# A change to a kernel

A Trainium2 kernel in raw Bass. Each change is traced through the code before it is run; then its result is given, and at the end why.

## The inputs

From the reference program:

~~~python
kernel_name = 'mk_prb_d1_jaxref_r4_421ae0'
_drawn_inputs = setup_inputs
def setup_inputs(seed: int=0):
    np.random.seed(seed)
    _w = jnp.asarray
    def _L0_attn_setup():
        import jax, jax.numpy as jnp
        import numpy as np
        D_MODEL = 256
        N_HEADS = 16
        HEAD_DIM = D_MODEL // N_HEADS
        BUCKET = 64
        key = jax.random.key(seed)
        k1, k2, k3 = jax.random.split(key, 3)
        B, T = (4, 1024)
        x = jax.random.normal(k1, (B, T, D_MODEL), dtype=jnp.float32)
        W_qkv = jax.random.normal(k2, (3 * D_MODEL, D_MODEL), dtype=jnp.float32) * D_MODEL ** (-0.5)
        W_out = jax.random.normal(k3, (D_MODEL, D_MODEL), dtype=jnp.float32) * D_MODEL ** (-0.5)
        return {'x': x, 'W_qkv': W_qkv, 'W_out': W_out}
    _L0_attn_in = _L0_attn_setup()
    def _L0_ffn_setup():
        import jax, jax.numpy as jnp
        import numpy as np
        BLOCK = 16
        _GRID = jnp.array([0.0, 0.5, 1.0, 1.5, 2.0, 3.0, 4.0, 6.0], dtype=jnp.float32)
        _MID = jnp.array([0.25, 0.75, 1.25, 1.75, 2.5, 3.5, 5.0], dtype=jnp.float32)
        def fp4_quant_dequant(x):
            shape = x.shape
            xb = x.reshape(shape[:-1] + (shape[-1] // BLOCK, BLOCK))
            scale = jnp.max(jnp.abs(xb), axis=-1, keepdims=True) / 6.0
            scale = jnp.maximum(scale, jnp.float32(1e-12))
            xn = xb / scale
            idx = jnp.searchsorted(_MID, jnp.abs(xn))
            q = _GRID[idx] * jnp.sign(xn) * scale
            return q.reshape(shape)
        def fp4_linear(x, w):
            xq = fp4_quant_dequant(x)
            wq = fp4_quant_dequant(w)
            return jnp.einsum('bsk,nk->bsn', xq, wq)
        key = jax.random.key(seed)
        k1, k2, k3, k4 = jax.random.split(key, 4)
        H, I = (256, 704)
        x = jax.random.normal(k1, (4, 1024, H), dtype=jnp.float32)
        w_gate = jax.random.normal(k2, (I, H), dtype=jnp.float32) * 0.02
        w_up = jax.random.normal(k3, (I, H), dtype=jnp.float32) * 0.02
        w_down = jax.random.normal(k4, (H, I), dtype=jnp.float32) * 0.02
        return {'x': x, 'w_gate': w_gate, 'w_up': w_up, 'w_down': w_down}
    _L0_ffn_in = _L0_ffn_setup()
    _d = {'L0_attn_x': _L0_attn_in['x'], 'L0_attn_W_qkv': _L0_attn_in['W_qkv'], 'L0_attn_W_out': _L0_attn_in['W_out'], 'L0_ffn_w_gate': _L0_ffn_in['w_gate'], 'L0_ffn_w_up': _L0_ffn_in['w_up'], 'L0_ffn_w_down': _L0_ffn_in['w_down']}
    _x0 = _d['L0_attn_x']
    _d['L0_attn_x'] = jax.random.normal(jax.random.fold_in(jax.random.key(seed), 1), (8, 2048, 256), dtype=_x0.dtype)
    del _x0
    return _d
def setup_inputs(seed=0):
    import zlib
    import numpy as np
    out = dict(_drawn_inputs(seed))
    spreads = {}
    factors = {}
    for name, (base, spread) in spreads.items():
        noise = np.random.default_rng([zlib.crc32(name.encode()), seed]).standard_normal(out[name].shape)
        drawn = base * np.exp(spread * noise) if base else spread * noise
        out[name] = jnp.asarray(drawn.astype(out[name].dtype))
    for name, factor in factors.items():
        out[name] = (out[name] * factor).astype(out[name].dtype)
    return out
~~~

## The kernel

This version passes the check below. Parts that the changes do not touch are left out, as marked.

~~~python
import concourse.bass as bass
from concourse import mybir
from contextlib import ExitStack
def linear_attention_fp4_ffn_block(nc, x, wqkv_t, wout_t, wgate, wup, wdown, out):
    fp32, fp16, bf16, i32, u16 = mybir.dt.float32, mybir.dt.float16, mybir.dt.bfloat16, mybir.dt.int32, mybir.dt.uint16
    ALU = mybir.AluOpType
    ACT = mybir.ActivationFunctionType
    AX = mybir.AxisListType
    ABSMAX = bass.bass_isa.ReduceOp.absmax
    P = 128
    NTOK, D = x.shape
    NT = NTOK // P
    NP = NT // 2
    HEADS, HD = 16, 16
    BUCKET = 64
    SEQ = 2048
    SEQ_TILES = SEQ // BUCKET
    KC = D // P
    HG = 2
    HH = HEADS // (2 * HG)
    VW = HH * HD
    CW = VW + HH
    SW = CW + HH
    F = wgate.shape[0]
    FH = F // 2
    BL = 16
    XB, FB = D // BL, F // BL
    HT = 2 * F // P
    FC = F // P
    FR = F - FC * P
    WR = 8
    WP = F // WR
    XS = 2.0 ** 11
    EPS = 1e-5
    SIX = 1.0 / 6.0
    TINY = 1e-12
    MSQ = float((0.185 * 2.0 ** 22) ** 0.5)
    MROUND = 563.0 * 8192.0 + 4096.0
    SIX_TIE = SIX * (1.0 + 2.5 * 2.0 ** -23)
    TIE = 1.0 - 2.0 ** -22
# ... lines 41 to 47 stand in the diff
        def sb(name, shape, dt=fp32):
            return ctx.enter_context(nc.sbuf_tensor(name, shape, dt))
        def pb(name):
            return ctx.enter_context(nc.psum_tensor(name, [P, 512], fp32))
        def sem(name):
            return ctx.enter_context(nc.semaphore(name))
        raw_qkv = sb("raw_qkv", [P, KC, 3 * D])
        raw_out = sb("raw_out", [P, KC, D])
        raw_gate = sb("raw_gate", [WP, WR, D])
        raw_up = sb("raw_up", [WP, WR, D])
        raw_down = sb("raw_down", [P, KC, F])
        w_qkv = sb("w_qkv", [P, 2, KC, 3 * D], fp16)
        w_out = sb("w_out", [P, 2, KC, D], fp16)
        w_gate = sb("w_gate", [P, 2, KC, F], fp16)
        w_up = sb("w_up", [P, 2, KC, F], fp16)
        w_down_cat = sb("w_down_cat", [P, HT, D], fp16)
# ... lines 64 to 69 left out
        q_cols = sb("q_cols", [P, KC, 3 * F], fp16)
# ... lines 71 to 82 left out
        ident16 = sb("ident16", [P, P], fp16)
# ... lines 84 to 89 left out
        xring = sb("xring", [P, XCH, 2, D])
# ... lines 91 to 118 left out
        xq_s = sb("xq_s", [P, 2, 2, D], fp16)
        xqt = sb("xqt", [P, 2, 2, D], fp16)
# ... lines 121 to 132 left out
        hq_s = q_flat[:, 0:4 * F].rearrange("p (t k) -> p t k", t=2)
        hqt = q_flat[:, 4 * F:4 * F + 2 * HT * P].rearrange("p (t m k) -> p t m k", t=2, k=P)
# ... lines 135 to 142 left out
        tr16 = trp[:, 0:2 * P].bitcast(fp16)
# ... lines 144 to 167 left out
        qkv_done = sem("qkv_done")
        q_max = sem("q_max")
        q_shift = sem("q_shift")
        q_exp = sem("q_exp")
        kv_done = sem("kv_done")
        qt_tr = sem("qt_tr")
        qt_done = sem("qt_done")
        ctx_done = sem("ctx_done")
        snap_done = sem("snap_done")
        num_done = sem("num_done")
        att_step = sem("att_step")
        att_tr = sem("att_tr")
        att_split = sem("att_split")
# ... lines 181 to 194 stand in the diff
        o_step = sem("o_step")
        x_dram = x.rearrange("(q s n t p) d -> q n s p t d", s=2, t=2, p=BUCKET, n=SEQ_TILES // 2)
        out_dram = out.rearrange("(q s n t p) d -> q n s p t d", s=2, t=2, p=BUCKET, n=SEQ_TILES // 2)
        def after(t, per=1, nth=None):
            nth = per if nth is None else nth
            if isinstance(t, int):
                return 0 if t < 0 else NT * per if t >= NT else t * per + nth
            return t * per + nth
        def begun(t):
            return not isinstance(t, int) or t >= 0
        def is_tile(t):
            return not isinstance(t, int) or 0 <= t < NT
        def pairs_of(ap):
            return ap.rearrange("p (o b i) -> p o b i", o=1, i=1).broadcast_to([P, BL // 2, ap.shape[1], 2])
        def twice(ap):
            return ap.rearrange("p (b i) -> p b i", i=1).broadcast_to([P, ap.shape[1], 2])
        def over_pairs(ap):
            return ap.rearrange("p (o c) -> p o c", o=1).broadcast_to([P, BL // 2, ap.shape[1]])
        block = ctx.enter_context(nc.Block())
        @block.sync
        def _(sp):
            step_rows = WP // (BL // 2)
            for done, dst, src in ((w_in[0], raw_gate, wgate), (w_in[1], raw_up, wup)):
                rows = src.rearrange("(o i p b) k -> o p b i k", i=2, p=step_rows, b=WR // 2)
                for o in range(BL // 2):
                    sp.dma_start(dst[o * step_rows:(o + 1) * step_rows, :, :].rearrange("p (b i) k -> p b i k", i=2),
                                 rows[o]).then_inc(done, 16)
            for done, dst, src in ((w_in[2], raw_down, wdown.rearrange("(c p) k -> p c k", p=P)),
                                   (w_in[3], raw_qkv, wqkv_t.rearrange("(c p) n -> p c n", p=P)),
                                   (w_in[4], raw_out, wout_t.rearrange("(c p) n -> p c n", p=P))):
                sp.dma_start(dst[:, :, :], src).then_inc(done, 16)
            SP_N = SEQ_TILES // 2
            halves = [slice(s * BUCKET, (s + 1) * BUCKET) for s in range(2)]
            def load(q, n):
# ... lines 229 to 261 stand in the diff
            nc.gpsimd.memset(ident32[:, :], 0.0).then_inc(pool_zero, 1)
            nc.gpsimd.memset(mask[:, :, :], 1.0).then_inc(pool_zero, 1)
            nc.gpsimd.memset(neg_half[:, :], -0.5).then_inc(pool_zero, 1)
            nc.gpsimd.memset(zeros16[:, :], 0.0).then_inc(pool_zero, 1)
            nc.gpsimd.memset(vaug[:, :, :, :, :, :], 0.0).then_inc(pool_zero, 1)
            nc.gpsimd.memset(var_mul[:, :], 1.0 / D * XS ** -2).then_inc(pool_zero, 1)
            nc.gpsimd.memset(var_add[:, :], EPS * XS ** -2).then_inc(pool_zero, 1)
            pool.wait_ge(pool_zero, 7)
            nc.gpsimd.affine_select(out=ident32[:, :], in_=ident32[:, :], compare_op=ALU.not_equal, fill=1.0,
                                    base=0, pattern=[[-1, P]], channel_multiplier=1).then_inc(pool_zero, 1)
            for i, (cols, pat) in enumerate(((mask[:, :, 0:VW].rearrange("p f (h e) -> p f h e", e=HD), [[-VW, 2], [-HD, HH], [0, HD]]),
                                             (mask[:, :, VW:CW], [[-VW, 2], [-HD, HH]]))):
                nc.gpsimd.affine_select(out=cols, in_=cols, compare_op=ALU.is_ge, fill=0.0, base=0,
                                        pattern=pat, channel_multiplier=1).then_inc(pool_zero, 1)
                pool.wait_ge(pool_zero, 9 + 2 * i)
                nc.gpsimd.affine_select(out=cols, in_=cols, compare_op=ALU.is_ge, fill=0.0, base=HD - 1,
                                        pattern=[[-step, n] for step, n in pat], channel_multiplier=-1).then_inc(pool_zero, 1)
            pool.wait_ge(pool_zero, 12)
            nc.gpsimd.tensor_copy(ident16[:, :], ident32[:, :]).then_inc(consts, 1)
# ... lines 281 to 284 left out
            nc.gpsimd.tensor_tensor(minus16[:, :], zeros16[:, 0:P], ident16[:, :], ALU.subtract).then_inc(minus_ready, 1)
# ... lines 286 to 290 left out
            def rstd_of(t, par):
# ... lines 292 to 294 left out
                if begun(t - 2):
# ... lines 296 to 308 left out
            def step(n, d):
                k, par, odd = 2 * n + d, d, 1 - d
# ... lines 311 to 313 left out
            for n, (w, dst) in enumerate(((raw_qkv, w_qkv), (raw_out, w_out))):
# ... lines 315 to 328 left out
            with pool.Fori(2, NP - 2) as n:
                for d in range(2):
                    step(n, d)
            for n in range(NP - 2, NP + 2):
# ... lines 333 to 335 left out
        def _(act):
# ... lines 337 to 339 left out
            def high_rows(m):
                act.wait_ge(mat_step[m], 9)
                nc.scalar.activation(q_rows[0:WP, m, 0, :].rearrange("p (x b i) -> p x b i", i=2, b=XB),
                                     mat_mid[m][:, :].rearrange("p (x i b) -> p x b i", i=2, b=XB), ACT.Copy).then_inc(mat_hi[m], 1)
            def copy_rows(m):
                for part in range(2):
                    for c in range(KC):
# ... lines 347 to 349 left out
                        nc.scalar.activation((w_gate, w_up)[m][:, part, c, :].rearrange("k (p r) -> k r p", r=WR),
                                             src.rearrange("k (r p) -> k r p", r=WR), ACT.Copy).then_inc(prep_ev, 1)
            def mean_waits(n, d):
# ... lines 353 to 356 left out
                if begun(t - 1):
                    act.wait_ge(squares_done, after(t - 1))
                if begun(t - 2):
                    act.wait_ge(rstd_step, after(t - 2, 4))
            def mean_of(n, d):
# ... lines 362 to 364 left out
                nc.scalar.activation(scratch[:, :], xring[:, (n + d // 2) % XCH, d % 2, :], ACT.Copy, scale=-1.0 / D,
# ... lines 366 to 370 left out
            def squares_of(n, d):
# ... lines 372 to 374 left out
                nc.scalar.activation(scratch[:, :], xring[:, (n + d // 2) % XCH, d % 2, :], ACT.Square,
                                     bias=neg_mean[:, d % 2, :], accum_out=squares[:, d % 2, :])\
                    .then_inc(squares_done, 1)
            def normalise_waits(t):
# ... lines 379 to 381 left out
                if begun(t - 2):
                    act.wait_ge(xnt_tr, after(t - 2))
                if begun(t - 2):
                    act.wait_ge(xq_step, after(t - 2, 8, 6))
            def normalise(n, d):
                if not is_tile(2 * n + d):
                    return
                nc.scalar.activation(xn[:, d % 2, :], xring[:, (n + d // 2) % XCH, d % 2, :], ACT.Identity,
                                     bias=shift[:, d % 2, :], scale=rstd[:, d % 2, :]).then_inc(xn_done, 1)
            def split_xnt(t, par, part):
                if not is_tile(t):
                    return
                act.wait_ge((xnt_tr, xnt_less)[part], after(t))
                if part == 0 and begun(t - 2):
                    act.wait_ge(qkv_done, after(t - 2))
                nc.scalar.activation(xnt[:, par, part, :], tr32, ACT.Copy).then_inc(xnt_split, 1)
            def exp_k(t, par):
# ... lines 399 to 404 left out
                for s in range(2):
                    rows = slice(s * BUCKET, (s + 1) * BUCKET)
                    nc.scalar.activation(vaug[rows, par, :, :, s, 0:VW].rearrange("p g f e -> p (g f) e"),
                                         kv[rows, D:2 * D].rearrange("p (o e) -> p o e", e=VW), ACT.Copy,
                                         scale=2.0 ** -19).then_inc(kv_done, 1)
            def exp_q(t, par):
# ... lines 411 to 413 left out
                if begun(t - 2):
                    act.wait_ge(qt_tr, after(t - 2))
                nc.scalar.activation(qexp[:, par, :], qsh[:, par, :], ACT.Exp, scale=c_q[:, :]).then_inc(q_exp, 1)
            def copy_qt(t, par):
                if not is_tile(t):
                    return
                act.wait_ge(qt_tr, after(t))
                if begun(t - 2):
                    act.wait_ge(num_done, after(t - 2))
                nc.scalar.activation(qt[:, par, :], tr32, ACT.Copy).then_inc(qt_done, 1)
            def split_att(t, par, part):
                if not is_tile(t):
                    return
                act.wait_ge((att_tr, att_less)[part], after(t))
# ... lines 428 to 441 stand in the diff
                act.wait_ge(gu_done, after(t, 2, half + 1))
                if begun(t - 1):
# ... lines 444 to 478 stand in the diff
            step(-2, 0)
            step(-2, 1)
            for n, (w, dst) in enumerate(((raw_qkv, w_qkv), (raw_out, w_out))):
                act.wait_ge(factors, 8)
                nc.scalar.activation(dst[:, 0, :, :], w[:, :, :], ACT.Copy, scale=wscale[:, n:n + 1]).then_inc(proj_hi, 1)
                nc.scalar.activation(w[:, :, :], w[:, :, :], ACT.Copy, scale=wscale[:, n:n + 1]).then_inc(proj_hi, 1)
            step(-1, 0)
            high_rows(0)
            magic_w(2)
            copy_rows(0)
            high_rows(1)
            act.wait_ge(factors, 11)
            step(-1, 1)
            copy_rows(1)
            for i, (dst, parts) in enumerate(((w_down_cat[:, 0:4, :], P), (w_down_cat[:, 4:8, :], P),
# ... lines 494 to 497 left out
                nc.scalar.activation(dst, src.rearrange("k (m n) -> k m n", n=D), ACT.Copy).then_inc(prep_ev, 1)
# ... lines 499 to 501 left out
            with act.Fori(2, NP - 2) as n:
                for d in range(2):
                    step(n, d)
            for n in range(NP - 2, NP + 2):
# ... lines 506 to 508 left out
        def _(dve):
# ... lines 510 to 559 left out
            def shift_q(t, par):
# ... lines 561 to 563 left out
                if begun(t - 2):
# ... lines 565 to 569 left out
            def snapshot(t):
# ... lines 571 to 573 left out
                if begun(t - 1):
# ... lines 575 to 579 left out
            def attention(t, par, part):
# ... lines 581 to 583 left out
                if part == 0:
                    dve.wait_ge(num_done, after(t))
                    if begun(t - 1):
# ... lines 587 to 595 left out
                if part == 3:
                    dve.wait_ge(att_step, after(t, 4, 3))
                    if begun(t - 2):
# ... lines 599 to 603 left out
            def gate_h(t, half, par):
# ... lines 605 to 607 left out
                if begun(t - 1):
# ... lines 609 to 612 left out
            def times_up(t, half, par):
# ... lines 614 to 616 left out
                if begun(t - 2):
                    dve.wait_ge(hq_step, after(t - 2, 14, 8))
                nc.vector.tensor_tensor(h[:, par, half * FH:(half + 1) * FH], ga[:, half, :],
                                        unit[(par + half) % 2][1][:, 0:FH], ALU.mult).then_inc(h_done, 1)
            def block_max_h(t, par):
# ... lines 622 to 624 left out
                nc.vector.tensor_reduce(hblk[:, 0, :], h[:, par, :].rearrange("p (o b i) -> p b o i", b=FB, i=2), AX.XY, ALU.max,
                                        apply_absolute_value=True).then_inc(hq_step, 1)
            def block_max_x(t, par):
# ... lines 628 to 630 left out
                nc.vector.tensor_reduce(xblk[:, 0, :], xn[:, par, :].rearrange("p (b j) -> p b j", j=BL), AX.X, ALU.max,
                                        apply_absolute_value=True).then_inc(xq_step, 1)
            def block_scales(t, par, u, upar):
                do_h, do_x = is_tile(t), is_tile(u)
                if do_x:
                    dve.wait_ge(xq_step, after(u, 8, 1))
                    nc.vector.tensor_scalar(xblk[:, 1, :], xblk[:, 0, :], SIX_TIE * 2.0 ** 11, XS * TINY * 2.0 ** 11, ALU.mult, ALU.max)\
                        .then_inc(xq_step, 1)
                if do_h:
                    dve.wait_ge(hq_step, after(t, 14, 1))
                    nc.vector.tensor_scalar(hblk[:, 1, :], hblk[:, 0, :], SIX_TIE, h_floor[:, :], ALU.mult, ALU.max)\
                        .then_inc(hq_step, 1)
                if do_x:
                    dve.wait_ge(xq_step, after(u, 8, 2))
                    nc.vector.reciprocal(xblk[:, 2, :], xblk[:, 1, :]).then_inc(xq_step, 1)
                if do_h:
                    dve.wait_ge(hq_step, after(t, 14, 2))
                    nc.vector.tensor_reduce(hrow[:, 0, :], hblk[:, 1, :], AX.X, ALU.max).then_inc(hq_step, 1)
                if do_h:
                    nc.vector.reciprocal(hblk[:, 2, :], hblk[:, 1, :]).then_inc(hq_step, 1)
                    dve.wait_ge(hq_step, after(t, 14, 3))
                    nc.vector.tensor_scalar(hrow[:, 1, :], hrow[:, 0, :], 2.0 ** -23, None, ALU.mult)\
                        .then_inc(hq_step, 1)
                if do_x:
                    nc.vector.tensor_copy(xs_hi[:, :].rearrange("p (b i) -> p b i", i=2), twice(xblk[:, 1, :])).then_inc(xq_step, 1)
                if do_h:
                    dve.wait_ge(hq_step, after(t, 14, 5))
                    nc.vector.reciprocal(hrow[:, 2, :], hrow[:, 1, :]).then_inc(hq_step, 1)
                if do_x:
                    dve.wait_ge(xq_step, after(u, 8, 4))
                    nc.vector.tensor_tensor(xs_lo[:, :].rearrange("p (b i) -> p b i", i=2), twice(xblk[:, 1, :]),
                                            xs_hi[:, :].rearrange("p (b i) -> p b i", i=2), ALU.subtract).then_inc(xq_step, 1)
                if do_h:
                    dve.wait_ge(hq_step, after(t, 14, 6))
                    nc.vector.tensor_scalar(hs_hi[:, :].rearrange("p (b i) -> p b i", i=2), twice(hblk[:, 1, :]), hrow[:, 2, :], None, ALU.mult)\
                        .then_inc(hq_step, 1)
            def over_scales_h(t, par):
                if not is_tile(t):
                    return
                dve.wait_ge(hq_step, after(t, 14, 4))
                if begun(t - 1):
                    dve.wait_ge(hq_step, after(t - 1, 14, 9))
                rows = lambda ap: ap.rearrange("p (o b i) -> p o b i", b=FB, i=2)
                nc.vector.tensor_tensor(rows(hv[:, :]), rows(h[:, par, :]), pairs_of(hblk[:, 2, :]), ALU.mult)\
                    .then_inc(hq_step, 1)
            def over_scales_x(t, par):
                if not is_tile(t):
                    return
                dve.wait_ge(xq_step, after(t, 8, 3))
                if begun(t - 1):
                    dve.wait_ge(xq_round, after(t - 1, 3, 1))
                nc.vector.tensor_tensor(xv[:, :].rearrange("p (o b i) -> p o b i", b=XB, i=2),
                                        xn[:, par, :].rearrange("p (b o i) -> p o b i", b=XB, i=2),
                                        pairs_of(xblk[:, 2, :]), ALU.mult).then_inc(xq_step, 1)
            def round_h(t, part):
                if not is_tile(t):
                    return
                if part == 0:
                    dve.wait_ge(hq_step, after(t, 14, 8))
                    nc.vector.tensor_scalar(hw[:, :], hv[:, :].bitcast(u16)[:, 1:2 * F:2], 1, None, ALU.bitwise_or)\
                        .then_inc(hq_step, 1)
                if part == 1:
                    dve.wait_ge(hq_step, after(t, 14, 9))
                    nc.vector.tensor_scalar(hu[:, :], hw[:, :].bitcast(bf16), 2.0 ** -14, None, ALU.mult)\
                        .then_inc(hq_step, 1)
                if part == 2:
                    dve.wait_ge(hq_step, after(t, 14, 10))
                    if begun(t - 1):
                        dve.wait_ge(hq_step, after(t - 1, 14))
                    nc.vector.tensor_scalar(hq[:, :], hu[:, :].bitcast(u16), GRID16, -GRID16, ALU.add, ALU.add)\
                        .then_inc(hq_step, 1)
            def round_x(t, part):
                if not is_tile(t):
                    return
                if part == 0:
                    dve.wait_ge(xq_step, after(t, 8, 6))
                    nc.vector.tensor_scalar(xw[:, :], xv[:, :].bitcast(u16)[:, 1:2 * D:2], 1, None, ALU.bitwise_or)\
                        .then_inc(xq_round, 1)
                if part == 1:
                    dve.wait_ge(xq_round, after(t, 3, 1))
                    nc.vector.tensor_scalar(xu[:, :], xw[:, :].bitcast(bf16), 2.0 ** -3, None, ALU.mult)\
                        .then_inc(xq_round, 1)
                if part == 2:
                    dve.wait_ge(xq_round, after(t, 3, 2))
                    if begun(t - 1):
                        dve.wait_ge(xq_step, after(t - 1, 8))
                    nc.vector.tensor_scalar(xq[:, :], xu[:, :].bitcast(u16), GRID16, -GRID16, ALU.add, ALU.add)\
                        .then_inc(xq_round, 1)
            def scale_h(t, par, part):
                if not is_tile(t):
                    return
# ... lines 722 to 728 stand in the diff
                if not is_tile(t):
                    return
                rows = lambda ap: ap.rearrange("p (o c) -> p o c", c=2 * XB)
# ... lines 732 to 738 stand in the diff
                    .then_inc(xq_step, 1)
            def row_factor(t, par):
                if not is_tile(t):
                    return
                dve.wait_ge(hq_step, after(t, 14, 7))
                nc.vector.scalar_tensor_tensor(hs_lo[:, :].rearrange("p (b i) -> p b i", i=2), twice(hblk[:, 1, :]), hrow[:, 2, :],
                                               hs_hi[:, :].rearrange("p (b i) -> p b i", i=2), ALU.mult,
                                               ALU.subtract).then_inc(hq_step, 1)
                if begun(t - 2):
                    dve.wait_ge(o_step, after(t - 2, 2))
                nc.vector.tensor_scalar(c_row[:, par, :], hrow[:, 1, :], c_d[:, :], None, ALU.mult)\
                    .then_inc(c_row_done, 1)
            def add_up(n, d, part):
                t = 2 * n + d
                if not is_tile(t):
                    return
                here = xring[:, (n + d // 2) % XCH, d % 2, :]
                if part == 0:
                    dve.wait_ge(proj_done, after(t))
                    if begun(t - 2):
                        dve.wait_ge(o_step, after(t - 2, 2))
                    nc.vector.scalar_tensor_tensor(osum[:, d % 2, :], attp, c_o[:, :], here, ALU.mult, ALU.add)\
                        .then_inc(o_step, 1)
                else:
                    dve.wait_ge(o_step, after(t, 2, 1))
                    dve.wait_ge(c_row_done, after(t))
                    nc.vector.scalar_tensor_tensor(here, downp, c_row[:, d % 2, :], osum[:, d % 2, :], ALU.mult,
# ... lines 766 to 773 stand in the diff
                over_scales_h(k - 1, odd)
                shift_q(k + 1, odd)
                add_up(n, d - 3, 0)
                round_h(k - 1, 0)
                over_scales_x(k + 2, par)
                round_h(k - 1, 1)
                add_up(n, d - 3, 1)
                round_h(k - 1, 2)
                gate_h(k, 0, par)
                row_factor(k - 1, odd)
                round_x(k + 2, 0)
                times_up(k, 0, par)
                round_x(k + 2, 1)
                attention(k, par, 0)
                scale_h(k - 1, odd, 0)
                scale_h(k - 1, odd, 1)
# ... lines 790 to 847 left out
            down = [mat_mid[2][:, c * F:(c + 1) * F].rearrange("p (o i b) -> p o b i", i=2, b=FB) for c in range(KC)]
            cols = lambda c, i: q_cols[:, c, i * F:(i + 1) * F].rearrange("p (o b i) -> p o b i", i=2, b=FB)
            for i in range(2):
                for c in range(KC):
                    nc.vector.tensor_copy(cols(c, i), down[c]).then_inc(mat_hi[2], 1)
            dve.wait_ge(mat_hi[2], KC)
            for c in range(KC):
# ... lines 855 to 859 left out
            with dve.Fori(2, NP - 2) as n:
                for d in range(2):
                    step(n, d)
            for n in range(NP - 2, NP + 2):
# ... lines 864 to 866 left out
        def _(pe):
            pe.wait_ge(consts, 7)
            pe.wait_ge(minus_ready, 1)
            def clear_context():
                nc.tensor.matmul(ctxp[:, 0:2 * HG * CW], zeros16[:, 0:P], zeros16[:, :], start=True, stop=True,
                                 skip_group_check=True).then_inc(ctx_done, 1)
            def three_passes(outs, stat_hi, stat_lo, hi, lo, first, last):
                for o, m in zip(outs, hi):
                    nc.tensor.matmul(o, stat_hi, m, start=first, stop=False)
                for o, m in zip(outs, lo):
                    nc.tensor.matmul(o, stat_hi, m, start=False, stop=False)
                for o, m in zip(outs, hi):
                    end = nc.tensor.matmul(o, stat_lo, m, start=False, stop=last)
                return end
            def transpose_xn(t, par):
# ... lines 882 to 893 stand in the diff
                last.then_inc(xnt_tr, 1)
            def less_xn(t, par):
                if not is_tile(t):
                    return
                pe.wait_ge(xnt_split, after(t, 2, 1))
                nc.tensor.matmul(tr32, minus16[:, :], xnt[:, par, 0, :], start=False, stop=True, skip_group_check=True)\
                    .then_inc(xnt_less, 1)
            def project_qkv(t, par):
                if not is_tile(t):
                    return
                pe.wait_ge(xnt_split, after(t, 2))
                if begun(t - 2):
                    pe.wait_ge(h_done, after(t - 2, 2, 1))
                outs = (unit[par][0][:, :], unit[par][1][:, 0:D])
                for c in range(KC):
                    hi, lo = ((w_qkv[:, s, c, D:3 * D], w_qkv[:, s, c, 0:D]) for s in range(2))
                    last = three_passes(outs, xnt[:, par, 0, c * P:(c + 1) * P], xnt[:, par, 1, c * P:(c + 1) * P],
                                        hi, lo, c == 0, c == KC - 1)
                last.then_inc(qkv_done, 1)
            def transpose_q(t, par):
                if not is_tile(t):
# ... lines 915 to 922 stand in the diff
                last.then_inc(qt_tr, 1)
            def bucket(t, par, clears):
                if not is_tile(t):
                    return
                pe.wait_ge(snap_done, after(t))
                pe.wait_ge(qt_done, after(t))
                if begun(t - 1):
                    pe.wait_ge(att_step, after(t - 1, 4))
                for g in range(HG):
                    for s in range(2):
                        rows = slice(s * BUCKET, (s + 1) * BUCKET)
                        last = nc.tensor.matmul(nump[rows, g * 2 * SW:(g + 1) * 2 * SW],
                                                qt[:, par, g * P + s * BUCKET:g * P + (s + 1) * BUCKET],
                                                snap[:, g, s, :, :].rearrange("p f c -> p (f c)"), start=True, stop=True)
                last.then_inc(num_done, 1)
                if clears:
                    clear_context()
                    return
                pe.wait_ge(kv_done, after(t, 3))
                for g in range(HG):
                    for f in range(2):
                        last = nc.tensor.matmul(ctxp[f * VW:(f + 1) * VW, g * 2 * CW:(g + 1) * 2 * CW],
                                                kexp[:, par, g * P + f * VW:g * P + (f + 1) * VW],
                                                vaug[:, par, g, f, :, :].rearrange("p s c -> p (s c)"),
                                                start=False, stop=False, skip_group_check=True)
                last.then_inc(ctx_done, 1)
            def transpose_att(t, par):
# ... lines 950 to 958 stand in the diff
                last.then_inc(att_tr, 1)
            def less_att(t, par):
                if not is_tile(t):
                    return
# ... lines 963 to 982 stand in the diff
                elif 0 in chunks:
                    pe.wait_ge(q_shift, after(t + 1))
                    pe.wait_ge(kv_done, after(t + 1, 3))
                cols = slice(half * FH, (half + 1) * FH)
                for c in chunks:
                    hi, lo = ((w_gate[:, s, c, cols], w_up[:, s, c, cols]) for s in range(2))
                    last = three_passes((gate[:, 0:FH], up[:, 0:FH]), xqt[:, par, 0, c * P:(c + 1) * P],
# ... lines 990 to 1011 stand in the diff
                pe.wait_ge(att_split, after(t, 2))
                if begun(t - 1):
                    pe.wait_ge(o_step, after(t - 1, 2))
                for c in range(KC):
                    three_passes((attp,), att_t[:, par, 0, c * P:(c + 1) * P], att_t[:, par, 1, c * P:(c + 1) * P],
                                 (w_out[:, 0, c, :],), (w_out[:, 1, c, :],), c == 0, c == KC - 1)
# ... lines 1018 to 1024 stand in the diff
                        nc.tensor.matmul(downp, hqt[:, par, m, :], w_down_lo[:, m, :], start=False, stop=False)
                nc.tensor.matmul(downp, hqt[0:FR, par, FC, :], w_down_lo[0:FR, FC, :], start=False, stop=True)\
# ... lines 1027 to 1048 stand in the diff
            step(-2, 1)
            step(-1, 0)
            for n in range(2):
                if n == 1:
                    pe.wait_ge(proj_lo, 1)
                    step(-1, 1)
                for part in range(2):
                    pe.wait_ge((mat_hi, mat_lo)[part][n], 1)
                    for c in range(KC):
                        i = n * 4 + part * 2 + c
                        if i > 3:
                            pe.wait_ge(prep_ev, i - 3)
                        bank = prep_banks[i % 4][:, :].bitcast(fp16)
                        for r in range(WR):
                            last = nc.tensor.transpose(bank[:, r * WP:(r + 1) * WP],
                                                       q_rows[0:WP, n, part, r * D + c * P:r * D + (c + 1) * P],
                                                       ident16[0:WP, 0:WP])
                        last.then_inc(prep_tr, 1)
            pe.wait_ge(mat_hi[2], 2 * KC)
            lo0 = 2 * F
            for i, starts in enumerate(([m * P for m in range(0, 4)], [m * P for m in range(4, 8)],
                                        [m * P for m in range(8, 11)], [lo0 + m * P for m in range(0, 4)],
                                        [lo0 + 4 * P], [lo0 + 5 * P])):
                if i == 3:
                    pe.wait_ge(mat_lo[2], KC)
# ... lines 1074 to 1076 left out
                for m, at in enumerate(starts):
                    for c in range(KC):
                        last = nc.tensor.transpose(bank[0:width, m * D + c * P:m * D + (c + 1) * P],
                                                   q_cols[:, c, at:at + width], ident16[:, :])
                last.then_inc(prep_tr, 1)
            pe.wait_ge(proj_lo, 2)
            pe.wait_ge(prep_ev, 14)
            seq_pairs = SEQ_TILES // 2
# ... lines 1085 to 1087 left out
            with pe.Fori(2, seq_pairs - 1) as n:
                for d in range(2):
                    step(n, d)
            with pe.Fori(1, NT // SEQ_TILES) as s:
                for d in range(2):
                    step(s * seq_pairs - 1, d, ends=(d == 1))
                with pe.Fori(0, seq_pairs - 1) as m:
                    for d in range(2):
                        step(s * seq_pairs + m, d)
            for n in range(NP - 1, NP + 1):
                for d in range(2):
                    step(n, d)
def kernel(L0_attn_x, L0_attn_W_qkv, L0_attn_W_out, L0_ffn_w_gate, L0_ffn_w_up, L0_ffn_w_down):
# ... lines 1101 to 1103 left out
    B, T, D = L0_attn_x.shape
# ... lines 1105 to 1125 left out
~~~

## The check

Each version is built for the chip and then run in the instruction-level simulator with its race detector on. The run must end, and the outputs must be finite and agree with the reference within bounds. A version can fail by a data race, a semaphore race, a deadlock, NaN or inf, wrong values, a read of memory that it has not written, or a refusal by the build. The simulator fills memory that was never written with NaN and refuses most reads of bytes that still belong to an earlier tile. The race detector takes semaphore waits and drains, with what follows from them, as order. Queue order serves between TensorE's matmuls and transposes, except in the row-tile case below; on another engine it does not order a compute instruction's write after an earlier compute instruction's read, whatever the distance. It also counts as data races, when nothing orders them, two engines on one PSUM bank and 32-partition quadrant, reads included; two matmuls from different row tiles of one tiling mode into one bank and quadrant; and two Pool instructions in which different Q7 cores both read or both write the same 16 partitions, the cores being counted from each operand's start partition. A wait on an engine's compute instruction covers its earlier compute instructions. Most reads of SBUF or PSUM bytes last written under another tensor's name are refused, padding included.

## Change 1, to the kernel above

~~~diff
--- before.py
+++ after.py
@@ -41,7 +41,8 @@
     UNTIE = 1.0 - 2.5 * 2.0 ** -23
     GRID16 = 1.5 * 2.0 ** 32
     XCH = 8
-    STORE_LAG = 4
+    STORE_LAG = 3
+    LOAD_LEAD = 4
     MATRICES = (("gate", WP, WR * D), ("up", WP, WR * D), ("down", P, KC * F))
     ctx = ExitStack()
     with ctx:
@@ -181,14 +182,13 @@
         att_less = sem("att_less")
         xq_step = sem("xq_step")
         xq_round = sem("xq_round")
-        xq_tr = sem("xq_tr")
         xqt_done = sem("xqt_done")
         gu_done = sem("gu_done")
         tanh_done = sem("tanh_done")
         ga_done = sem("ga_done")
         h_done = sem("h_done")
         hq_step = sem("hq_step")
-        hq_tr = sem("hq_tr")
+        sp_turn = sem("sp_turn")
         hqt_done = sem("hqt_done")
         c_row_done = sem("c_row_done")
         proj_done = sem("proj_done")
@@ -229,33 +229,74 @@
                 i = q * SP_N + n
                 if not isinstance(i, int) or i >= 1:
                     sp.wait_ge(x_in, i * 32)
+                sp.sem_inc(sp_turn, 1)
                 if not isinstance(i, int) or i >= XCH:
                     sp.wait_ge(x_out, (i - XCH + 1) * 32)
+                sp.sem_inc(sp_turn, 1)
                 for s in range(2):
                     sp.dma_start(xring[halves[s], n % XCH, :, :], x_dram[q, n, s]).then_inc(x_in, 16)
             def store(q, n):
                 i = q * SP_N + n
                 if not isinstance(i, int) or i >= 1:
                     sp.wait_ge(x_out, i * 32)
+                sp.sem_inc(sp_turn, 1)
                 sp.wait_ge(o_step, (i + 1) * 4)
+                sp.sem_inc(sp_turn, 1)
                 for s in range(2):
                     sp.dma_start(out_dram[q, n, s], xring[halves[s], n % XCH, :, :]).then_inc(x_out, 16)
-            for n in range(XCH):
+            def turn_xq(t, par):
+                if not is_tile(t):
+                    return
+                sp.wait_ge(xq_step, after(t, 8))
+                sp.sem_inc(sp_turn, 1)
+                if begun(t - 2):
+                    sp.wait_ge(gu_done, after(t - 2, 2))
+                sp.sem_inc(sp_turn, 1)
+                sp.dma_start_transpose(xqt[:, par, :, :].rearrange("p s (c k) -> p (s c) k", k=P),
+                                       xq_s[:, par, :, :].rearrange("p s k -> p (s k)")).then_inc(xqt_done, 16)
+            def turn_h(t, par):
+                if not is_tile(t):
+                    return
+                sp.wait_ge(hq_step, after(t, 14))
+                sp.sem_inc(sp_turn, 1)
+                if begun(t - 2):
+                    sp.wait_ge(proj_done, after(t - 2))
+                sp.sem_inc(sp_turn, 1)
+                sp.dma_start_transpose(hqt[:, par, :, :], hq_s[:, par, :]).then_inc(hqt_done, 16)
+            def turn(i):
+                for d in range(2):
+                    turn_xq(2 * i + d + 1, 1 - d)
+                    turn_h(2 * i + d - 1, 1 - d)
+            def pair(q, n, loads=True, stores=True):
+                turn(q * SP_N + n)
+                if loads:
+                    load(*((q, n + LOAD_LEAD) if not isinstance(n, int) or n + LOAD_LEAD < SP_N else (q + 1, n + LOAD_LEAD - SP_N)))
+                if stores:
+                    store(*((q, n - STORE_LAG) if not isinstance(n, int) or n >= STORE_LAG else (q - 1, n - STORE_LAG + SP_N)))
+            last = NT // SEQ_TILES - 1
+            for n in range(LOAD_LEAD):
                 load(0, n)
-                if n >= STORE_LAG:
-                    store(0, n - STORE_LAG)
-            with sp.Fori(XCH, SP_N) as n:
-                load(0, n)
-                store(0, n - STORE_LAG)
-            with sp.Fori(1, NT // SEQ_TILES) as q:
+            turn(-1)
+            for n in range(STORE_LAG):
+                pair(0, n, stores=False)
+            for n in range(STORE_LAG, 2 * LOAD_LEAD):
+                pair(0, n)
+            with sp.Fori(2 * LOAD_LEAD, SP_N - LOAD_LEAD) as n:
+                pair(0, n)
+            with sp.Fori(1, last) as q:
+                for n in range(SP_N - LOAD_LEAD, SP_N):
+                    pair(q - 1, n)
                 for n in range(STORE_LAG):
-                    load(q, n)
-                    store(q - 1, SP_N - STORE_LAG + n)
-                with sp.Fori(STORE_LAG, SP_N) as n:
-                    load(q, n)
-                    store(q, n - STORE_LAG)
+                    pair(q, n)
+                with sp.Fori(STORE_LAG, SP_N - LOAD_LEAD) as n:
+                    pair(q, n)
+            for n in range(SP_N - LOAD_LEAD, SP_N):
+                pair(last - 1, n)
+            for n in range(SP_N):
+                pair(last, n, loads=(n < SP_N - LOAD_LEAD))
+            turn(NP)
             for n in range(SP_N - STORE_LAG, SP_N):
-                store(NT // SEQ_TILES - 1, n)
+                store(last, n)
             sp.wait_ge(x_out, NP * 32)
         @block.gpsimd
         def _(pool):
@@ -428,14 +469,6 @@
                 if part == 0 and begun(t - 2):
                     act.wait_ge(proj_done, after(t - 2))
                 nc.scalar.activation(att_t[:, par, part, :], tr32, ACT.Copy).then_inc(att_split, 1)
-            def copy_xqt(t, par):
-                if not is_tile(t):
-                    return
-                act.wait_ge(xq_tr, after(t))
-                if begun(t - 2):
-                    act.wait_ge(gu_done, after(t - 2, 2))
-                nc.scalar.activation(xqt[:, par, :, :], tr16.rearrange("p (s k) -> p s k", s=2), ACT.Copy)\
-                    .then_inc(xqt_done, 1)
             def tanh_gate(t, half, par):
                 if not is_tile(t):
                     return
@@ -444,35 +477,22 @@
                     act.wait_ge(ga_done, after(t - 1, 2, half + 1))
                 nc.scalar.activation(th[:, half, :], unit[(par + half) % 2][0][:, 0:FH], ACT.Tanh, scale=c_g[:, :])\
                     .then_inc(tanh_done, 1)
-            def copy_hqt(t, par, fill):
-                if not is_tile(t):
-                    return
-                m0, m1 = 4 * fill, min(4 * fill + 4, HT)
-                act.wait_ge(hq_tr, after(t, 3, fill + 1))
-                if begun(t - 2):
-                    act.wait_ge(proj_done, after(t - 2))
-                nc.scalar.activation(hqt[:, par, m0:m1, :], tr16[:, 0:(m1 - m0) * P]
-                                     .rearrange("p (m k) -> p m k", k=P), ACT.Copy).then_inc(hqt_done, 1)
             def step(n, d):
                 k, par, odd = 2 * n + d, d, 1 - d
-                copy_hqt(k - 2, par, 0)
                 split_att(k - 1, odd, 0)
                 exp_k(k + 1, odd)
                 split_att(k - 1, odd, 1)
-                copy_hqt(k - 2, par, 1)
-                copy_hqt(k - 2, par, 2)
                 exp_q(k + 1, odd)
                 tanh_gate(k, 0, par)
                 split_xnt(k + 2, par, 0)
                 normalise_waits(k + 3)
                 mean_waits(n, d + 4)
+                split_xnt(k + 2, par, 1)
                 tanh_gate(k, 1, par)
-                split_xnt(k + 2, par, 1)
-                copy_qt(k + 1, odd)
                 normalise(n, d + 3)
                 mean_of(n, d + 4)
                 squares_wait(k + 4)
-                copy_xqt(k + 1, odd)
+                copy_qt(k + 1, odd)
                 squares_of(n, d + 4)
             magic_w(0)
             magic_w(1)
@@ -722,7 +742,7 @@
                 rows = lambda ap: ap.rearrange("p (o c) -> p o c", c=2 * FB)
                 dve.wait_ge(hq_step, after(t, 14, 12))
                 if begun(t - 2):
-                    dve.wait_ge(hq_tr, after(t - 2, 3))
+                    dve.wait_ge(hqt_done, after(t - 2) * 16)
                 nc.vector.tensor_tensor(rows(hq_s[:, par, part * F:(part + 1) * F]), rows(hq[:, :].bitcast(fp16)),
                                         over_pairs((hs_hi, hs_lo)[part][:, :]), ALU.mult).then_inc(hq_step, 1)
             def scale_x(t, par):
@@ -732,7 +752,7 @@
                 dve.wait_ge(xq_round, after(t, 3))
                 dve.wait_ge(xq_step, after(t, 8, 5))
                 if begun(t - 2):
-                    dve.wait_ge(xq_tr, after(t - 2))
+                    dve.wait_ge(xqt_done, after(t - 2) * 16)
                 nc.vector.tensor_tensor(rows(xq_s[:, par, 0, :]), rows(xq[:, :].bitcast(fp16)), over_pairs(xs_hi[:, :]), ALU.mult)\
                     .then_inc(xq_step, 1)
                 nc.vector.tensor_tensor(rows(xq_s[:, par, 1, :]), rows(xq[:, :].bitcast(fp16)), over_pairs(xs_lo[:, :]), ALU.mult)\
@@ -766,8 +786,8 @@
                                                    ALU.add).then_inc(o_step, 1)
             def step(n, d):
                 k, par, odd = 2 * n + d, d, 1 - d
+                scale_x(k + 1, odd)
                 block_max_x(k + 2, par)
-                scale_x(k + 1, odd)
                 block_max_h(k - 1, odd)
                 block_scales(k - 1, odd, k + 2, par)
                 max_q(k + 1, odd)
@@ -882,12 +902,12 @@
                 if not is_tile(t):
                     return
                 pe.wait_ge(xn_done, after(t))
-                if begun(t - 4):
-                    pe.wait_ge(hqt_done, after(t - 4, 3))
+                if begun(t - 3):
+                    pe.wait_ge(att_split, after(t - 3, 2))
+                elif begun(t - 2):
+                    pe.wait_ge(qt_done, after(t - 2))
                 elif t > 0:
                     pe.wait_ge(xnt_split, after(t - 1, 2))
-                    pe.wait_ge(xqt_done, after(t - 2))
-                    pe.wait_ge(att_split, after(t - 3, 2))
                 for c in range(KC):
                     last = nc.tensor.matmul(tr32[:, c * P:(c + 1) * P], xn[:, par, c * P:(c + 1) * P], ident32[:, :],
                                             start=(c == 0), stop=False, is_transpose=True, skip_group_check=True)
@@ -915,8 +935,8 @@
                     return
                 pe.wait_ge(q_exp, after(t))
                 pe.wait_ge(xnt_split, after(t + 1, 2))
-                if begun(t - 3):
-                    pe.wait_ge(hqt_done, after(t - 3, 3))
+                if begun(t - 2):
+                    pe.wait_ge(att_split, after(t - 2, 2))
                 for c in range(KC):
                     last = nc.tensor.transpose(tr32[:, c * P:(c + 1) * P], qexp[:, par, c * P:(c + 1) * P],
                                                ident32[:, :])
@@ -950,9 +970,7 @@
                 if not is_tile(t):
                     return
                 pe.wait_ge(att_step, after(t, 4))
-                if begun(t - 1):
-                    pe.wait_ge(hqt_done, after(t - 1, 3, 1))
-                pe.wait_ge(xqt_done, after(t + 1))
+                pe.wait_ge(qt_done, after(t + 1))
                 for c in range(KC):
                     last = nc.tensor.matmul(tr32[:, c * P:(c + 1) * P], att[:, par, c * P:(c + 1) * P], ident32[:, :],
                                             start=(c == 0), stop=False, is_transpose=True, skip_group_check=True)
@@ -963,20 +981,11 @@
                 pe.wait_ge(att_split, after(t, 2, 1))
                 nc.tensor.matmul(tr32, minus16[:, :], att_t[:, par, 0, :], start=False, stop=True, skip_group_check=True)\
                     .then_inc(att_less, 1)
-            def transpose_xq(t, par):
-                if not is_tile(t):
-                    return
-                pe.wait_ge(xq_step, after(t, 8))
-                pe.wait_ge(qt_done, after(t))
-                for i in range(2 * KC):
-                    last = nc.tensor.transpose(tr16[:, i * P:(i + 1) * P],
-                                               xq_s[:, par, i // KC, (i % KC) * P:(i % KC + 1) * P], ident16[:, :])
-                last.then_inc(xq_tr, 1)
             def gate_up(t, half, par, chunks=range(KC)):
                 if not is_tile(t):
                     return
                 gate, up = unit[(par + half) % 2]
-                pe.wait_ge(xqt_done, after(t))
+                pe.wait_ge(xqt_done, after(t) * 16)
                 if half == 0:
                     if begun(t - 1) and 0 in chunks:
                         pe.wait_ge(h_done, after(t - 1, 2))
@@ -990,22 +999,6 @@
                                         xqt[:, par, 1, c * P:(c + 1) * P], hi, lo, c == 0, c == KC - 1)
                 if KC - 1 in chunks:
                     last.then_inc(gu_done, 1)
-            def transpose_h(t, par, fill):
-                if not is_tile(t):
-                    return
-                pe.wait_ge(hq_step, after(t, 14))
-                if fill == 0:
-                    pe.wait_ge(xqt_done, after(t + 2))
-                    if begun(t - 1):
-                        pe.wait_ge(hqt_done, after(t - 1, 3))
-                else:
-                    pe.wait_ge(hqt_done, after(t, 3, fill))
-                if fill == 1:
-                    pe.wait_ge(att_split, after(t + 1, 2))
-                for i, m in enumerate(range(4 * fill, min(4 * fill + 4, HT))):
-                    last = nc.tensor.transpose(tr16[:, i * P:(i + 1) * P], hq_s[:, par, m * P:(m + 1) * P],
-                                               ident16[:, :])
-                last.then_inc(hq_tr, 1)
             def project_att(t, par):
                 if not is_tile(t):
                     return
@@ -1018,7 +1011,7 @@
             def project_h(t, par):
                 if not is_tile(t):
                     return
-                pe.wait_ge(hqt_done, after(t, 3))
+                pe.wait_ge(hqt_done, after(t) * 16)
                 for m in range(HT):
                     nc.tensor.matmul(downp, hqt[:, par, m, :], w_down_cat[:, m, :], start=(m == 0), stop=False)
                     if m < FC:
@@ -1027,22 +1020,17 @@
                     .then_inc(proj_done, 1)
             def step(n, d, ends=False):
                 k, par, odd = 2 * n + d, d, 1 - d
-                transpose_h(k - 2, par, 0)
                 project_qkv(k + 1, odd)
                 transpose_att(k - 1, odd)
                 bucket(k, par, ends)
                 less_att(k - 1, odd)
-                gate_up(k, 0, par, (0,))
-                transpose_h(k - 2, par, 1)
-                gate_up(k, 0, par, (1,))
-                transpose_h(k - 2, par, 2)
+                gate_up(k, 0, par)
+                transpose_xn(k + 2, par)
                 gate_up(k, 1, par, (0,))
-                transpose_xn(k + 2, par)
+                less_xn(k + 2, par)
                 gate_up(k, 1, par, (1,))
-                less_xn(k + 2, par)
                 transpose_q(k + 1, odd)
                 project_att(k - 2, par)
-                transpose_xq(k + 1, odd)
                 project_h(k - 2, par)
             clear_context()
             step(-2, 0)
~~~

### Trace

1. Hunks in order.
 - Constants: `STORE_LAG` goes from 4 to 3, and `LOAD_LEAD = 4` is new.
 - Semaphores: `xq_tr` and `hq_tr` go, `sp_turn` comes.
 - SP: `turn_xq` and `turn_h` issue DMA transposes into `xqt` and `hqt`, adding 16 to `xqt_done` or `hqt_done`; the load/store loops become `pair`.
 - ACT: `copy_xqt` and `copy_hqt` go; `copy_qt` and `split_xnt(.., 1)` move.
 - DVE: `scale_h` and `scale_x` wait on the DMA counts; `scale_x` moves ahead of `block_max_x`.
 - PE: `transpose_xq` and `transpose_h` go; the waits around `tr32` change; `gate_up` and `project_h` wait `after(t) * 16`; `step` is reordered.

2. Shapes. D = 256 and F = 704, so HT = 11. `hq_s[:, par, :]` is [128, 1408] and `hqt[:, par, :, :]` is [128, 11, 128]. `xq_s` gives [128, 512] into [128, 4, 128]. All are fp16, 128 partitions, SBUF destination, issued from SP. The Trainium skill (DMA: Bandwidth & Descriptors) asks for HWDGE, 2-byte dtype, partitions a multiple of 16 and an SBUF target; these are met. All transposes are on one stream, so the two-stream corruption does not arise.

3. Loop ranges. NT = 128, NP = 64, SP_N = 16, last = 7. `turn(-1)` does xq(0). `turn(i)` does xq(2i+1), h(2i-1), xq(2i+2), h(2i). `turn(63)` does xq(127), h(125), h(126); `turn(64)` does h(127). Every tile appears once, and `par` = 1-d matches its parity. Loads: 0..3 first, then pair i loads i+4; the final 4 pairs skip. Stores: pair i stores i-3, the tail stores 13..15. Counts are complete.

4. Can SP block itself? Pair i's `load` of i+4 waits `x_out` for (i-3)*32, which stores through pair i-4 supply; pair i-1 issued store i-4. h(2i) comes from DVE step 2i+1, while ACT reaches `mean_of` for tile 2i+5, in pair i+2. Pairs up to i+3 were already loaded. Store i-3 needs tiles through 2i-5, whose `add_up` lies at step 2i-2. No cycle is found here.

5. `tr32` hand-offs on PE. Step k goes att(k-1), xn(k+2), q(k+1). `transpose_att(k-1)` waits `qt_done, after(k)`, the previous user. `transpose_xn(k+2)` waits `att_split, after(t - 3, 2)`, that is tile k-1, both parts. `transpose_q(k+1)` waits `xnt_split, after(t + 1, 2)`. For t = 2 the `elif begun(t - 2)` branch waits on qt(0); for t = 1 it is `xnt_split` of tile 0. The single user chain is closed. ACT's order att, xn part 0, xn part 1, qt agrees with PE's, with `tanh_gate(k, 0)` following `gate_up(k, 0)`, so no deadlock appears.

6. Overwrites of the DMA buffers. `xqt[par]` for t is written after `gu_done, after(t - 2, 2)`, when both halves of tile t-2 have been read. `hqt[par]` waits `proj_done, after(t - 2)`. `xq_s[par]` is rewritten after `xqt_done, after(t - 2) * 16`, and `hq_s[par]` likewise. Provided the count means what it says, these close. That proviso is the next question.

7. Can another transpose's increments meet a wait for tile t? The Trainium skill says on the DMA page that a DMA's semaphore counts up to 16 independently finishing engines, and that two DMAs in flight on one semaphore let a later one's early completions fill the earlier one's count. The old producers were ACT copies adding 1 each in order; the new ones are DMAs. `load` guards against this with `sp.wait_ge(x_in, i * 32)` before issuing, and `store` with `sp.wait_ge(x_out, i * 32)`. `turn_xq` has no wait on `xqt_done`.

8. An indirect order is sought: must xqt(t-1) be complete before SP issues xqt(t)? `turn_xq(t)` waits `xq_step, after(t, 8)` and `gu_done, after(t - 2, 2)`. The second proves only xqt(t-2). The first comes from `scale_x(t)`, now the first call of DVE step t-1. Its own DMA wait is `after(t - 2) * 16`. Earlier DVE work ends with step t-2, whose `gate_h(t-2)` rests on `gate_up(t-2)`, thus on xqt(t-2) again. Step t-2's other printed waits reach `num_done` of tile t-2 and `proj_done` of tile t-5, both ahead of PE's first wait for xqt(t-1), in `gate_up(t-1, 0)` at PE step t-1.

9. SP's calls between them: for t = 2i+2, `turn_h(2i-1)` waits on hq(2i-1), finished in DVE step 2i, and `proj_done` of tile 2i-3; neither needs xqt(2i+1). For odd t, `turn_h`, a load and a store of an older pair intervene; none waits on xqt(t-1). `sp_turn` is incremented but never waited on. Some helper bodies are left out, yet no printed line supplies the order.

10. Numbers at i = 0: xq(0) is issued; then xq(1) is issued after `xq_step` >= 16, from `scale_x(1)` in DVE step 0, with no `gu_done` wait as t-2 < 0. PE's `gate_up(0)` waits `xqt_done` >= 16. xq(0) may have given fewer than 16 while xq(1) adds the remainder. In the middle, t = 40: PE waits for 656, with xqt(41) issuable on `gu_done` of tile 39 alone.

11. Does queue order on SP rescue this? The DMA page says completion is not FIFO per issuing engine and that a shared queue is no substitute for the wait. It does not.

12. `hqt_done` has the same shape. `turn_h(t)` waits hq(t), made at DVE step t+1, and `proj_done` of tile t-2; hqt(t-1) is awaited by PE `project_h(t-1)` at the end of PE step t+1, which `scale_h(t)` does not depend on. Two `hqt` transposes can also share the count.

13. Weighing. Shapes, loop counts, deadlock and the `tr32` chain hold. The standing fault is two DMA transposes outstanding on one semaphore, with waits for the earlier one that the later one's increments can help meet. In time a whole DVE step separates them, so values would probably come out right, but a detector that counts waits, not time, as order should report the semaphore. The data race on `xqt` is a consequence of the same gap. The forecast is a semaphore race on `xqt_done` at the first tiles; the residual doubt is whether transposes on one queue are treated as ordered.

Verdict before the run: it fails with a semaphore race (chance of passing: 27 in 100).

### Result

The version failed with a semaphore race.

~~~text
SemaphoreRace: PE (I-3985) waits for semaphore $151 xqt_done >= 16, which can be met by SP (I-93) (incremented it to 16) and also by SP (I-97) (incremented it to 32): on hardware the wait may pass after either.
~~~

## Trying a fix

Step 10 found this: I-93 and I-97 fit the transposes of tiles 0 and 1, and PE's `xqt_done >= 16` is the wait of `gate_up(0)`. Each `turn_xq` needs the previous transpose's full count first, and by step 12 `turn_h` needs the same for `hqt_done`.

~~~diff
--- before.py
+++ after.py
@@ -248,4 +248,7 @@
                 if not is_tile(t):
                     return
+                if begun(t - 1):
+                    sp.wait_ge(xqt_done, after(t - 1) * 16)
+                sp.sem_inc(sp_turn, 1)
                 sp.wait_ge(xq_step, after(t, 8))
                 sp.sem_inc(sp_turn, 1)
@@ -258,4 +261,7 @@
                 if not is_tile(t):
                     return
+                if begun(t - 1):
+                    sp.wait_ge(hqt_done, after(t - 1) * 16)
+                sp.sem_inc(sp_turn, 1)
                 sp.wait_ge(hq_step, after(t, 14))
                 sp.sem_inc(sp_turn, 1)
~~~

Tile t's increments now follow the full count of tile t-1, so every wait in `gate_up`, `project_h`, `scale_x` and `scale_h` has one way to be met. SP waits only for transposes it has already issued, so no new cycle arises. `sp_turn` gains 256 counts that nothing waits on. The remaining doubt is a data race that the first report hid, perhaps in left-out lines; passing is likely. Chance of passing: 77 in 100.

The patched version passed the check.

The run confirms that the two guarded transposes pass the check together; neither hunk was tested alone, and the patched version was not run on a chip. It cures the fault: each shared count reaches one tile's total before the next tile's transpose is issued. It gives up overlap between consecutive transposes of one kind, and SP's later loads and stores queue behind the new waits. The DMA transposes all stay.

## Why change 1 failed

The deciding rule comes from the Trainium skill's DMA page: a DMA's engines finish independently, so two DMAs in flight can fill one count together. An increment that a wait did not count is safe when ordered after that wait, or after the increments that the wait counted. Before the change, in-order `nc.scalar.activation` copies incremented `xqt_done` and `hqt_done`.

A chip could be harmed: the skill page records stale reads on trn2 from this sharing. This kernel was not run there.

The trace in hindsight. The forecast before the first run was right. Steps 7 and 8 decided it, and step 10 named the tiles and the count.

Step 3 is false: "last = 7". NT // SEQ_TILES is 128 // 32 = 4, so `last` is 3; the 64 pairs still come out.

Step 10 is false in "issuable on `gu_done` of tile 39 alone": `turn_xq(41)` also waits `xq_step` >= 336, as step 8 itself states for the general case.

Step 13's doubt whether transposes on one queue count as ordered is settled for their completion increments: the check does not take them as ordered. Step 12's second fault, on `hqt_done`, was not reported; the patched version guards it with its own wait in `turn_h`.

To carry over. When several DMAs increment one semaphore, as when they replace in-order engine copies, check for each wait that every increment it does not count is ordered after that wait or after the increments that it counts. Waiting out the previous DMA before issuing the next one gives that order; here, where each wait counts through a single tile, a guard on the DMA two tiles back did not.
